# Layer-1 aggregation of the first GNN: next layer's fp16 scale computed during blocks 1 and 2 instead of before the last block, with adjacency turning split around it

A Trainium2 kernel in raw Bass, reviewed for correctness before it was run.

## The reference

~~~python
import numpy as np
import jax
import jax.numpy as jnp
def _softmax(x, axis=-1):
    return jax.nn.softmax(x, axis=axis)
def _gelu(x):
    return jax.nn.gelu(x, approximate=True)
def _silu(x):
    return jax.nn.silu(x)
def _sigmoid(x):
    return jax.nn.sigmoid(x)
def _layernorm(x, axis=-1, eps=1e-05):
    m = jnp.mean(x, axis=axis, keepdims=True)
    v = jnp.var(x, axis=axis, keepdims=True)
    return (x - m) / jnp.sqrt(v + eps)
def _scatter_add(tgt, idx, src, axis=0):
    return tgt.at[idx].add(src)
def _segment_sum(src, seg, n):
    return jax.ops.segment_sum(src, seg, n)
kernel_name = 'mk_gnn_ffn_d2_gnn_r16_5e4a3f'
def setup_inputs(seed: int=0):
    np.random.seed(seed)
    _w = jnp.asarray
    def _rec_inputs():
        import jax
        import jax.numpy as jnp
        _gk = jax.random.key(seed)
        x = -0.0003713 + 1 * jax.random.normal(jax.random.fold_in(_gk, 1), (3125, 256), jnp.float32)
        _s = jax.random.randint(jax.random.fold_in(_gk, 2), (25000,), 0, 3125, jnp.int32)
        _d = jax.random.randint(jax.random.fold_in(_gk, 3), (25000,), 0, 3125, jnp.int32)
        _loop = jnp.arange(3125, dtype=jnp.int32)
        src = jnp.concatenate([_s, _d, _loop])
        dst = jnp.concatenate([_d, _s, _loop])
        _o = jnp.argsort(dst, stable=True)
        src = src[_o]
        dst = dst[_o]
        return (x, src, dst)
    x, src, dst = _rec_inputs()
    def _L0_gnn_setup():
        import jax, jax.numpy as jnp
        import numpy as np
        N = 3125
        E = 25000
        DIMS = [(256, 512), (512, 512), (512, 256)]
        EPS = 1e-05
        def _sage_bn_relu(h, src, dst, Wl, bl, Wr, gamma, beta):
            agg = jax.ops.segment_sum(h[src], dst, num_segments=N)
            deg = jax.ops.segment_sum(jnp.ones((src.shape[0],), h.dtype), dst, num_segments=N)
            mean_agg = agg / jnp.maximum(deg, 1.0)[:, None]
            out = mean_agg @ Wl + bl + h @ Wr
            mu = out.mean(axis=0)
            var = out.var(axis=0)
            out = (out - mu) * jax.lax.rsqrt(var + EPS) * gamma + beta
            return jax.nn.relu(out)
        key = jax.random.key(seed)
        ks = jax.random.split(key, 2 + 3 * len(DIMS))
        inp = {}
        inp['x'] = jax.random.normal(ks[0], (N, DIMS[0][0]), jnp.float32)
        inp['edge_index'] = jax.random.randint(ks[1], (2, E), 0, N, dtype=jnp.int64)
        for i, (di, do) in enumerate(DIMS):
            s = 1.0 / np.sqrt(di)
            k0, k1, k2 = jax.random.split(ks[2 + i], 3)
            inp[f'Wl{i}'] = jax.random.uniform(k0, (di, do), jnp.float32, -s, s)
            inp[f'bl{i}'] = jax.random.uniform(k1, (do,), jnp.float32, -s, s)
            inp[f'Wr{i}'] = jax.random.uniform(k2, (di, do), jnp.float32, -s, s)
            inp[f'gamma{i}'] = jnp.ones((do,), jnp.float32)
            inp[f'beta{i}'] = jnp.zeros((do,), jnp.float32)
        return inp
    _L0_gnn_all = _L0_gnn_setup()
    _L0_gnn_in = {k: v for k, v in _L0_gnn_all.items() if k in ('Wl0', 'bl0', 'Wr0', 'gamma0', 'beta0', 'Wl1', 'bl1', 'Wr1', 'gamma1', 'beta1', 'Wl2', 'bl2', 'Wr2', 'gamma2', 'beta2')}
    del _L0_gnn_all
    def _L0_ffn_setup():
        import jax, jax.numpy as jnp
        import numpy as np
        DIM = 256
        H = 8
        D = 64
        G = 64
        INNER = H * D
        SCALE = D ** (-0.5)
        key = jax.random.key(seed)
        ks = jax.random.split(key, 12)
        B, N = (4, 1024)
        x = jax.random.normal(ks[0], (B, N, DIM), dtype=jnp.float32)
        s = lambda fan_in: 1.0 / np.sqrt(fan_in)
        W_fx = jax.random.normal(ks[1], (DIM, INNER), dtype=jnp.float32) * s(DIM)
        b_fx = jnp.zeros((INNER,), dtype=jnp.float32)
        W_x = jax.random.normal(ks[2], (DIM, INNER), dtype=jnp.float32) * s(DIM)
        b_x = jnp.zeros((INNER,), dtype=jnp.float32)
        A = jax.random.normal(ks[3], (G, D), dtype=jnp.float32)
        Q, _ = jnp.linalg.qr(A.T)
        W_slice = Q[:, :G].astype(jnp.float32)
        b_slice = jnp.zeros((G,), dtype=jnp.float32)
        W_q = jax.random.normal(ks[4], (D, D), dtype=jnp.float32) * s(D)
        W_k = jax.random.normal(ks[5], (D, D), dtype=jnp.float32) * s(D)
        W_v = jax.random.normal(ks[6], (D, D), dtype=jnp.float32) * s(D)
        W_out = jax.random.normal(ks[7], (INNER, DIM), dtype=jnp.float32) * s(INNER)
        b_out = jnp.zeros((DIM,), dtype=jnp.float32)
        temperature = jnp.ones((1, H, 1, 1), dtype=jnp.float32) * 0.5
        return {'x': x, 'W_fx': W_fx, 'b_fx': b_fx, 'W_x': W_x, 'b_x': b_x, 'W_slice': W_slice, 'b_slice': b_slice, 'W_q': W_q, 'W_k': W_k, 'W_v': W_v, 'W_out': W_out, 'b_out': b_out, 'temperature': temperature}
    _L0_ffn_all = _L0_ffn_setup()
    _L0_ffn_in = {k: v for k, v in _L0_ffn_all.items() if k in ('W_fx', 'b_fx', 'W_x', 'b_x', 'W_slice', 'b_slice', 'W_q', 'W_k', 'W_v', 'W_out', 'b_out', 'temperature')}
    del _L0_ffn_all
    def _L1_gnn_setup():
        import jax, jax.numpy as jnp
        import numpy as np
        N_NODES = 6250
        F_DIM = 256
        NNZ = 100000
        def _prelu(x, a):
            return jnp.where(x >= 0, x, a * x)
        def _hconv(x, W, b, src, dst, n):
            xt = x @ W
            ones = jnp.ones(src.shape, xt.dtype)
            D = jax.ops.segment_sum(ones, src, num_segments=n)
            B = jax.ops.segment_sum(ones, dst, num_segments=n)
            Dinv = jnp.where(D > 0, 1.0 / D, 0.0)
            Binv = jnp.where(B > 0, 1.0 / B, 0.0)
            m = jax.ops.segment_sum(xt[src], dst, num_segments=n) * Binv[:, None]
            out = jax.ops.segment_sum(m[dst], src, num_segments=n) * Dinv[:, None]
            return out + b
        key = jax.random.key(seed)
        k0, k1, k2, k3 = jax.random.split(key, 4)
        x = jax.random.normal(k0, (N_NODES, F_DIM), dtype=jnp.float32)
        edge_index = jax.random.randint(k1, (2, NNZ), 0, N_NODES, dtype=jnp.int32)
        scale = (2.0 / F_DIM) ** 0.5
        W1 = jax.random.normal(k2, (F_DIM, F_DIM), dtype=jnp.float32) * scale
        W2 = jax.random.normal(k3, (F_DIM, F_DIM), dtype=jnp.float32) * scale
        b1 = jnp.zeros((F_DIM,), jnp.float32)
        b2 = jnp.zeros((F_DIM,), jnp.float32)
        a = jnp.full((1,), 0.25, jnp.float32)
        return {'x': x, 'edge_index': edge_index, 'W1': W1, 'b1': b1, 'W2': W2, 'b2': b2, 'a': a}
    _L1_gnn_all = _L1_gnn_setup()
    _L1_gnn_in = {k: v for k, v in _L1_gnn_all.items() if k in ('W1', 'b1', 'W2', 'b2', 'a')}
    del _L1_gnn_all
    def _L1_ffn_setup():
        import jax, jax.numpy as jnp
        import numpy as np
        TOP_K = 2
        LN_EPS = 1e-05
        key = jax.random.key(seed)
        ks = jax.random.split(key, 8)
        B, S, D, E, H = (16, 1024, 256, 8, 1024)
        x = jax.random.normal(ks[0], (B, S, D), dtype=jnp.float32)
        Wr = jax.random.normal(ks[1], (D, E), dtype=jnp.float32) * 0.1
        br = jnp.zeros((E,), dtype=jnp.float32)
        ln_g = jnp.ones((E, D), dtype=jnp.float32)
        ln_b = jnp.zeros((E, D), dtype=jnp.float32)
        W1 = jax.random.normal(ks[2], (E, D, H), dtype=jnp.float32) * (1.0 / np.sqrt(D))
        b1 = jnp.zeros((E, H), dtype=jnp.float32)
        W2 = jax.random.normal(ks[3], (E, H, D), dtype=jnp.float32) * (1.0 / np.sqrt(H))
        b2 = jnp.zeros((E, D), dtype=jnp.float32)
        return {'x': x, 'Wr': Wr, 'br': br, 'ln_g': ln_g, 'ln_b': ln_b, 'W1': W1, 'b1': b1, 'W2': W2, 'b2': b2}
    _L1_ffn_all = _L1_ffn_setup()
    _L1_ffn_in = {k: v for k, v in _L1_ffn_all.items() if k in ('Wr', 'br', 'ln_g', 'ln_b', 'W1', 'b1', 'W2', 'b2')}
    del _L1_ffn_all
    return {'x': x, 'src': src, 'dst': dst, 'L0_gnn_Wl0': _L0_gnn_in['Wl0'], 'L0_gnn_bl0': _L0_gnn_in['bl0'], 'L0_gnn_Wr0': _L0_gnn_in['Wr0'], 'L0_gnn_gamma0': _L0_gnn_in['gamma0'], 'L0_gnn_beta0': _L0_gnn_in['beta0'], 'L0_gnn_Wl1': _L0_gnn_in['Wl1'], 'L0_gnn_bl1': _L0_gnn_in['bl1'], 'L0_gnn_Wr1': _L0_gnn_in['Wr1'], 'L0_gnn_gamma1': _L0_gnn_in['gamma1'], 'L0_gnn_beta1': _L0_gnn_in['beta1'], 'L0_gnn_Wl2': _L0_gnn_in['Wl2'], 'L0_gnn_bl2': _L0_gnn_in['bl2'], 'L0_gnn_Wr2': _L0_gnn_in['Wr2'], 'L0_gnn_gamma2': _L0_gnn_in['gamma2'], 'L0_gnn_beta2': _L0_gnn_in['beta2'], 'L0_ffn_W_fx': _L0_ffn_in['W_fx'], 'L0_ffn_b_fx': _L0_ffn_in['b_fx'], 'L0_ffn_W_x': _L0_ffn_in['W_x'], 'L0_ffn_b_x': _L0_ffn_in['b_x'], 'L0_ffn_W_slice': _L0_ffn_in['W_slice'], 'L0_ffn_b_slice': _L0_ffn_in['b_slice'], 'L0_ffn_W_q': _L0_ffn_in['W_q'], 'L0_ffn_W_k': _L0_ffn_in['W_k'], 'L0_ffn_W_v': _L0_ffn_in['W_v'], 'L0_ffn_W_out': _L0_ffn_in['W_out'], 'L0_ffn_b_out': _L0_ffn_in['b_out'], 'L0_ffn_temperature': _L0_ffn_in['temperature'], 'L1_gnn_W1': _L1_gnn_in['W1'], 'L1_gnn_b1': _L1_gnn_in['b1'], 'L1_gnn_W2': _L1_gnn_in['W2'], 'L1_gnn_b2': _L1_gnn_in['b2'], 'L1_gnn_a': _L1_gnn_in['a'], 'L1_ffn_Wr': _L1_ffn_in['Wr'], 'L1_ffn_br': _L1_ffn_in['br'], 'L1_ffn_ln_g': _L1_ffn_in['ln_g'], 'L1_ffn_ln_b': _L1_ffn_in['ln_b'], 'L1_ffn_W1': _L1_ffn_in['W1'], 'L1_ffn_b1': _L1_ffn_in['b1'], 'L1_ffn_W2': _L1_ffn_in['W2'], 'L1_ffn_b2': _L1_ffn_in['b2']}
def reference(x, src, dst, L0_gnn_Wl0, L0_gnn_bl0, L0_gnn_Wr0, L0_gnn_gamma0, L0_gnn_beta0, L0_gnn_Wl1, L0_gnn_bl1, L0_gnn_Wr1, L0_gnn_gamma1, L0_gnn_beta1, L0_gnn_Wl2, L0_gnn_bl2, L0_gnn_Wr2, L0_gnn_gamma2, L0_gnn_beta2, L0_ffn_W_fx, L0_ffn_b_fx, L0_ffn_W_x, L0_ffn_b_x, L0_ffn_W_slice, L0_ffn_b_slice, L0_ffn_W_q, L0_ffn_W_k, L0_ffn_W_v, L0_ffn_W_out, L0_ffn_b_out, L0_ffn_temperature, L1_gnn_W1, L1_gnn_b1, L1_gnn_W2, L1_gnn_b2, L1_gnn_a, L1_ffn_Wr, L1_ffn_br, L1_ffn_ln_g, L1_ffn_ln_b, L1_ffn_W1, L1_ffn_b1, L1_ffn_W2, L1_ffn_b2):
    import jax
    import jax.numpy as jnp
    def _L0_gnn_ref(x, edge_index, Wl0, bl0, Wr0, gamma0, beta0, Wl1, bl1, Wr1, gamma1, beta1, Wl2, bl2, Wr2, gamma2, beta2):
        import jax, jax.numpy as jnp
        import numpy as np
        N = 3125
        E = 25000
        DIMS = [(256, 512), (512, 512), (512, 256)]
        EPS = 1e-05
        def _sage_bn_relu(h, src, dst, Wl, bl, Wr, gamma, beta):
            agg = jax.ops.segment_sum(h[src], dst, num_segments=N)
            deg = jax.ops.segment_sum(jnp.ones((src.shape[0],), h.dtype), dst, num_segments=N)
            mean_agg = agg / jnp.maximum(deg, 1.0)[:, None]
            out = mean_agg @ Wl + bl + h @ Wr
            mu = out.mean(axis=0)
            var = out.var(axis=0)
            out = (out - mu) * jax.lax.rsqrt(var + EPS) * gamma + beta
            return jax.nn.relu(out)
        src, dst = (edge_index[0], edge_index[1])
        params = [(Wl0, bl0, Wr0, gamma0, beta0), (Wl1, bl1, Wr1, gamma1, beta1), (Wl2, bl2, Wr2, gamma2, beta2)]
        h = x
        for Wl, bl, Wr, g, b in params:
            h = _sage_bn_relu(h, src, dst, Wl, bl, Wr, g, b)
        return h
    def _L0_ffn_ref(x, W_fx, b_fx, W_x, b_x, W_slice, b_slice, W_q, W_k, W_v, W_out, b_out, temperature):
        import jax, jax.numpy as jnp
        import numpy as np
        DIM = 256
        H = 8
        D = 64
        G = 64
        INNER = H * D
        SCALE = D ** (-0.5)
        B, N, _ = x.shape
        fx_mid = (x @ W_fx + b_fx).reshape(B, N, H, D).transpose(0, 2, 1, 3)
        x_mid = (x @ W_x + b_x).reshape(B, N, H, D).transpose(0, 2, 1, 3)
        temp = jnp.clip(temperature, 0.1, 5.0)
        slice_weights = jax.nn.softmax((x_mid @ W_slice + b_slice) / temp, axis=-1)
        slice_norm = slice_weights.sum(axis=2)
        slice_token = jnp.einsum('bhnc,bhng->bhgc', fx_mid, slice_weights)
        slice_token = slice_token / (slice_norm[..., None] + 1e-05)
        q = slice_token @ W_q
        k = slice_token @ W_k
        v = slice_token @ W_v
        attn = jax.nn.softmax(jnp.einsum('bhgc,bhkc->bhgk', q, k) * SCALE, axis=-1)
        out_slice = jnp.einsum('bhgk,bhkc->bhgc', attn, v)
        out_x = jnp.einsum('bhgc,bhng->bhnc', out_slice, slice_weights)
        out_x = out_x.transpose(0, 2, 1, 3).reshape(B, N, INNER)
        return out_x @ W_out + b_out
    def _L1_gnn_ref(x, edge_index, W1, b1, W2, b2, a):
        import jax, jax.numpy as jnp
        import numpy as np
        N_NODES = 6250
        F_DIM = 256
        NNZ = 100000
        def _prelu(x, a):
            return jnp.where(x >= 0, x, a * x)
        def _hconv(x, W, b, src, dst, n):
            xt = x @ W
            ones = jnp.ones(src.shape, xt.dtype)
            D = jax.ops.segment_sum(ones, src, num_segments=n)
            B = jax.ops.segment_sum(ones, dst, num_segments=n)
            Dinv = jnp.where(D > 0, 1.0 / D, 0.0)
            Binv = jnp.where(B > 0, 1.0 / B, 0.0)
            m = jax.ops.segment_sum(xt[src], dst, num_segments=n) * Binv[:, None]
            out = jax.ops.segment_sum(m[dst], src, num_segments=n) * Dinv[:, None]
            return out + b
        src, dst = (edge_index[0], edge_index[1])
        n = x.shape[0]
        h = _prelu(_hconv(x, W1, b1, src, dst, n), a)
        h = _hconv(h, W2, b2, src, dst, n) + x
        return _prelu(h, a)
    def _L1_ffn_ref(x, Wr, br, ln_g, ln_b, W1, b1, W2, b2):
        import jax, jax.numpy as jnp
        import numpy as np
        TOP_K = 2
        LN_EPS = 1e-05
        B, S, D = x.shape
        N = B * S
        xt = x.reshape(N, D)
        logits = xt @ Wr + br
        probs = jax.nn.softmax(logits, axis=-1)
        top_p, top_idx = jax.lax.top_k(probs, TOP_K)
        weights = top_p / top_p.sum(axis=-1, keepdims=True)
        mu = xt.mean(axis=-1, keepdims=True)
        var = ((xt - mu) ** 2).mean(axis=-1, keepdims=True)
        xn = (xt - mu) * jax.lax.rsqrt(var + LN_EPS)
        xe = xn[None, :, :] * ln_g[:, None, :] + ln_b[:, None, :]
        h = jax.nn.gelu(jnp.einsum('end,edh->enh', xe, W1) + b1[:, None, :], approximate=False)
        y = jnp.einsum('enh,ehd->end', h, W2) + b2[:, None, :]
        y_tok = jnp.transpose(y, (1, 0, 2))
        sel = jnp.take_along_axis(y_tok, top_idx[:, :, None], axis=1)
        out = (weights[:, :, None] * sel).sum(axis=1)
        return out.reshape(B, S, D)
    edge_index = jnp.stack([src, dst])
    x = x + _L0_gnn_ref(_layernorm(x, axis=-1), edge_index, L0_gnn_Wl0, L0_gnn_bl0, L0_gnn_Wr0, L0_gnn_gamma0, L0_gnn_beta0, L0_gnn_Wl1, L0_gnn_bl1, L0_gnn_Wr1, L0_gnn_gamma1, L0_gnn_beta1, L0_gnn_Wl2, L0_gnn_bl2, L0_gnn_Wr2, L0_gnn_gamma2, L0_gnn_beta2)
    x = x + _L0_ffn_ref(_layernorm(x, axis=-1)[None], L0_ffn_W_fx, L0_ffn_b_fx, L0_ffn_W_x, L0_ffn_b_x, L0_ffn_W_slice, L0_ffn_b_slice, L0_ffn_W_q, L0_ffn_W_k, L0_ffn_W_v, L0_ffn_W_out, L0_ffn_b_out, L0_ffn_temperature)[0]
    x = x + _L1_gnn_ref(_layernorm(x, axis=-1), edge_index, L1_gnn_W1, L1_gnn_b1, L1_gnn_W2, L1_gnn_b2, L1_gnn_a)
    x = x + _L1_ffn_ref(_layernorm(x, axis=-1)[None], L1_ffn_Wr, L1_ffn_br, L1_ffn_ln_g, L1_ffn_ln_b, L1_ffn_W1, L1_ffn_b1, L1_ffn_W2, L1_ffn_b2)[0]
    return x
_drawn_inputs = setup_inputs
def setup_inputs(seed=0):
    import zlib
    import numpy as np
    out = dict(_drawn_inputs(seed))
    spreads = {'L0_gnn_gamma0': (1.0, 0.2),
     'L0_gnn_beta0': (0.0, 0.1),
     'L0_gnn_gamma1': (1.0, 0.2),
     'L0_gnn_beta1': (0.0, 0.1),
     'L0_gnn_gamma2': (1.0, 0.2),
     'L0_gnn_beta2': (0.0, 0.1),
     'L0_ffn_b_fx': (0.0, 0.1),
     'L0_ffn_b_x': (0.0, 0.591),
     'L0_ffn_b_slice': (0.0, 0.8),
     'L0_ffn_b_out': (0.0, 0.1),
     'L0_ffn_temperature': (0.5, 0.6),
     'L1_gnn_b1': (0.0, 0.1),
     'L1_gnn_b2': (0.0, 0.1),
     'L1_ffn_br': (0.0, 0.1),
     'L1_ffn_ln_g': (1.0, 0.2),
     'L1_ffn_ln_b': (0.0, 0.297),
     'L1_ffn_b1': (0.0, 0.307),
     'L1_ffn_b2': (0.0, 0.1)}
    factors = {'L0_gnn_bl0': 8.0,
     'L0_gnn_bl1': 8.0,
     'L0_gnn_bl2': 8.0,
     'L0_ffn_W_x': 6.377,
     'L0_ffn_W_slice': 6.522,
     'L0_ffn_W_q': 8.0,
     'L0_ffn_W_k': 8.0}
    for name, (base, spread) in spreads.items():
        noise = np.random.default_rng([zlib.crc32(name.encode()), seed]).standard_normal(out[name].shape)
        drawn = base * np.exp(spread * noise) if base else spread * noise
        out[name] = jnp.asarray(drawn.astype(out[name].dtype))
    for name, factor in factors.items():
        out[name] = (out[name] * factor).astype(out[name].dtype)
    return out
~~~

## The kernel before

This version passed the check below.

Parts that the change does not touch are left out, as marked.

~~~python
import concourse.bass as bass
from concourse import mybir
from contextlib import ExitStack, contextmanager
P = 128
N = 3125
EDGES = 53125
F = 256
HID = 512
T = -(-N // P)
TAIL = N - (T - 1) * P
BT = 5
NB = T // BT
BC = BT * P
TURNS = 3
XT = -(-TURNS * BT * BC // (2 * 256))
HB = BC // 2
LAST = N - (NB - 1) * BC - HB
EC = -(-EDGES // P)
GQ = 8
GE = GQ * P
NG = EC // GQ
RW = 512
ER = EC * P // RW
RQ = RW // P
LOOK = 4
GROUP = GQ * 16
AROW = T * BC
ZW = 2000
ASIZE = NB * P * AROW
EPS = 1e-5
LN_SCALE = 1024.0
BN_BOUND = 56.0
SCOL = 340
HEADS, DH, G = 8, 64, 64
EXPERTS, EH = 8, 1024
CAP = 256
CHUNKS = (2 * N + EXPERTS * (CAP - 1)) // CAP
SLOTS = CHUNKS * CAP
CT = CAP // P
SC = SLOTS // P
TR = 4 * P
EK = EH // P
EV = EK + 4
fp32, fp16, i32, u32 = mybir.dt.float32, mybir.dt.float16, mybir.dt.int32, mybir.dt.uint32
ALU, ACT, AX = mybir.AluOpType, mybir.ActivationFunctionType, mybir.AxisListType
class Order:
    def __init__(self, eng, sem):
        self.eng, self.sem, self.base, self.n, self.turn, self.per = eng, sem, 0, 0, None, 0
    def mark(self, ins):
        ins.then_inc(self.sem, 1)
        self.n += 1
    def settle(self):
        if self.turn is None:
            self.eng.wait_ge(self.sem, self.base + self.n)
# ... lines 55 to 72 left out
def build(nc, x, src, dst, w, out):
    ctx = ExitStack()
    with ctx:
        def sb(name, shape, dt=fp32):
            return ctx.enter_context(nc.sbuf_tensor(name, shape, dt))
        def sem(name):
            return ctx.enter_context(nc.semaphore(name))
        def dram(name, shape, dt):
            return nc.dram_tensor(name, shape, dt, kind="Internal").ap()
# ... lines 82 to 132 left out
        ps = ctx.enter_context(nc.psum_tensor("ps", [P, 8, 512], fp32))
# ... lines 134 to 314 left out
        DIMS = [(2, 4), (4, 4), (4, 2)]
        PASSES = [1, 2, 1]
        FIRST = [0, NB, 3 * NB, 4 * NB]
# ... lines 318 to 411 left out
        def _(pool):
# ... lines 413 to 465 left out
            pool.wait_ge(ent[1][5], NB * 8 + 1)
            pool.dma_start(wr3, w["L0_gnn_Wr2"].rearrange("(d p) f -> p d f", p=P)).then_inc(w2_in, 16)
            pool.dma_start(wl3, w["L0_gnn_Wl2"].rearrange("(d p) f -> p d f", p=P)).then_inc(w2_in, 16)
            pool.wait_ge(chunk_used[NB - 1], FIRST[3] + 1)
            pool.wait_ge(agg[2][0], 2 * NB + 2)
# ... lines 471 to 527 left out
        def _(act):
# ... lines 529 to 532 left out
            for l in range(3):
                act.sem_inc(ent[l][1], 1)
                act.sem_inc(ent[l][4], 1)
                act.sem_inc(ent[l][6], 1 if l == 0 else 4)
            act.wait_ge(zero_ready, 1)
            for b in range(NB):
# ... lines 539 to 555 left out
            def products_done(b, fo):
                rps, rdone = ent[0][5:7]
                wait(rps, b * 4 + (fo + 2))
                k = 2 * (fo % 2)
                nc.scalar.activation(two(tfeat[:, fo, nodes(b)]), ps[:, k:k + 2, 0:HB],
                                     ACT.Identity, bias=vec[0][:, 0, fo:fo + 1]).then_inc(rdone, 1)
            def half_nodes(b, h):
                return bass.ds(b * BC + h * HB, HB)
            def half_relu(l, b, h):
                nfo = DIMS[l][1]
                if not isinstance(b, int) or b > 0:
                    wait(ent[l][5], (b - 1) * (2 * nfo) + ((h + 1) * nfo + 1))
                for f in range(4):
                    nc.scalar.activation(feat[:, f, h * HB:(h + 1) * HB], tfeat[:, f, half_nodes(b, h)], ACT.Relu,
                                         bias=bn_k[:, 3, f:f + 1], scale=bn_k[:, 0, f:f + 1]).then_inc(ent[l][0], 1)
            def half_done(l, b, h, c=HB):
                nfo = DIMS[l][1]
                rps, rdone = ent[l][5:7]
                for fo in range(nfo):
                    n = h * nfo + fo
                    wait(rps, b * (2 * nfo) + (n + 2))
                    nc.scalar.activation(tfeat[:, fo, bass.ds(b * BC + h * HB, c)], ps[:, 4 + n % 4, 0:c],
                                         ACT.Identity, bias=vec[l][:, 0, fo:fo + 1]).then_inc(rdone, 1)
            ln_sqrt(1)
# ... lines 580 to 584 left out
            with act.Fori(0, NB) as b:
# ... lines 586 to 589 left out
                wait(rps, b * 4 + 1)
                nc.scalar.activation(feat[:, 0:2, :], ps[:, 0:4, :].rearrange("p (f k) c -> p f (k c)", f=2)[:, :, 0:BC], ACT.Copy).then_inc(tcopied, 1)
                for fo in range(4):
                    products_done(b, fo)
# ... lines 594 to 602 left out
            def store_turned(n):
                sb_, db, s = n // NB, n % NB, n % TURNS
                wait(ad_turned[s], 16 * BT * (n // TURNS + 1))
                act.dma_start(ad[:, sb_, db * BT * BC:(db + 1) * BT * BC], turned[s].rearrange("p i c -> p (i c)")).then_inc(ad_out[s], 16)
            def turn_adjacency(first, end):
                for n in range(first, end):
                    sb_, db, s = n // NB, n % NB, n % TURNS
                    if n >= TURNS:
                        wait(ad_out[s], 16 * (n // TURNS))
                    for j in range(BT):
                        t = sb_ * BT + j
                        act.dma_start_transpose(turned[s][:, :, j * P:(j + 1) * P], at[:, db, t * BC:(t + 1) * BC]).then_inc(ad_turned[s], 16)
                    if n >= 1:
                        store_turned(n - 1)
                if end == NB * NB:
                    store_turned(end - 1)
            for l in (1, 2):
                rows, hi, lo, tps, tcopied, rps, rdone = ent[l]
                nfo = DIMS[l][1]
                hh, _ = halves(HID)
                wait(bn_done, l)
                wait(sc_ready, l)
                def high_rows(b, tiles):
                    for i in tiles:
                        wait(tps, b * BT + (i + 2))
                        t = bass.ds(b * BT + i, 1)
                        if l == 1:
                            nc.scalar.activation(hh[:, t, :], ps[:, i % 4:i % 4 + 1, :], ACT.Copy, scale=scale_of(1)[:, 0:1]).then_inc(hi, 1)
                        else:
                            nc.scalar.activation(halves(F)[0][:, t, :], ps[:, i % 4:i % 4 + 1, 0:F], ACT.Copy, scale=scale_of(2)[:, 0:1]).then_inc(hi, 1)
                def enter_block(b, last):
                    half_relu(l, b, 1)
                    high_rows(b, (0, 1))
                    half_done(l, b, 0)
                    high_rows(b, (2, 3))
                    if not last:
                        half_relu(l, b + 1, 0)
                    high_rows(b, (4,))
                    half_done(l, b, 1, LAST if last else HB)
                half_relu(l, 0, 0)
                enter_block(0, False)
                with act.Fori(1, NB - 1) as b:
                    enter_block(b, False)
                enter_block(NB - 1, True)
                if l == 1:
                    turn_adjacency(0, NB * NB)
                    wait(c_sum, 1)
                    nc.scalar.activation(w3norm, ps[:, 7, SCOL - 1:SCOL], ACT.Sqrt, scale=float(HID)).then_inc(c_norm, 1)
                bn_sqrt(2 + l, nfo)
            rows, lo, tps = ent[3]
            wait(bn_done, 3)
            with act.Fori(0, NB) as b:
                wait(tps, b * BT + 1)
                for f in range(2):
                    nc.scalar.activation(feat[:, f, :], tfeat[:, f, nodes(b)], ACT.Relu,
                                         bias=bn_k[:, 3, f:f + 1], scale=bn_k[:, 0, f:f + 1]).then_inc(rows, 1)
            act.sem_inc(f_tcp, 1)
            act.sem_inc(f_swc, 2)
            for s in (conv[2], r_tcp, e_gelu):
                act.sem_inc(s, 1)
            ln_sqrt(5)
            def transposed_copy(b, i, tps, tcp, bank, columns, base=0):
                wait(tps, b * BT + (base + BT + i + 1))
                nc.scalar.activation(columns, ps[:, bank, 0:F].rearrange("p (f c) -> p f c", f=2), ACT.Copy).then_inc(tcp, 1)
            def f_copy(t, i):
                wait(f_tps, t + 1)
                nc.scalar.activation(feat[:, 0:2, i * P:(i + 1) * P], ps[:, 7, 0:F].rearrange("p (f c) -> p f c", f=2), ACT.Copy).then_inc(f_tcp, 1)
            def f_exps(t, i):
                wait(f_sub, t + 2)
                nc.scalar.activation(logit[:, i % 3, :], logit[:, i % 3, :], ACT.Exp).then_inc(f_exp, 1)
            def f_weights(t, i):
                wait(f_used, t + (BT + 1))
                nc.scalar.activation(tfeat[:, :, bass.ds(t * P, P)], ps[:, 2 + i % 2, :].rearrange("p (k c) -> p k c", k=4), ACT.Copy).then_inc(f_swc, 1)
            three_stages(act.Fori(1, NB), f_copy, f_exps, f_weights)
            wait(f_dve, 7)
            nc.scalar.activation(att, att, ACT.Exp, scale=DH ** -0.5).then_inc(f_act, 1)
            wait(f_swc, T + 2)
            with act.Fori(0, NB) as b:
                for i in range(BT):
                    wait(f_rps, b * BT + (i + 1))
                    nc.scalar.activation(feat[:, :, i * P:(i + 1) * P], tfeat[:, :, bass.ds(b * BC + i * P, P)], ACT.Copy).then_inc(f_slot, 1)
            ln_sqrt(6)
            wait(c_sum, 2)
            nc.scalar.activation(wnorm, ps[:, 7, 200:202], ACT.Sqrt, scale=float(F)).then_inc(c_norm, 1)
            def conv_rows(k):
                _, tps, tcp, xps, hi, _ = conv
                def copy(t, i):
                    wait(tps, t + (k * T + BT + 1))
                    nc.scalar.activation(feat[:, 0:2, i * P:(i + 1) * P], ps[:, i % 2, 0:F].rearrange("p (f c) -> p f c", f=2), ACT.Copy).then_inc(tcp, 1)
                def high(t, i):
                    wait(xps, t + (k * T + 1))
# ... lines 694 to 706 left out
            with act.Fori(0, NB) as b:
# ... lines 708 to 711 left out
                for i in range(BT):
                    transposed_copy(b, i, r_tps, r_tcp, 5 + i % 2, feat[:, 0:2, i * P:(i + 1) * P])
                wait(e_xn, b * BT + BT)
                act.dma_start(xn_rows[bass.ds(b * BC, BC), :].rearrange("(t p) d -> p t d", p=P), xn[:, blk, :]).then_inc(xn_stored, 16)
# ... lines 716 to 725 left out
        def _(dve):
            o = Order(dve, dve_order)
            V = nc.vector
# ... lines 729 to 734 left out
            def step(ins):
                o.mark(ins)
                o.settle()
            dve.wait_ge(edges_in, 16 * 6)
            step(V.tensor_scalar(eint[:, 2, :], eint[:, 0, :], 7, None, ALU.arith_shift_right))
            o.mark(V.tensor_copy(eflt[:, 0:3, :], eint[:, 0:3, :]))
            o.settle()
            step(V.tensor_scalar(eflt[:, 3, :], eflt[:, 1, :], float(BC), None, ALU.is_ge))
            for k in range(2, NB):
# ... lines 744 to 766 left out
            for d in range(2):
                V.tensor_tensor(wxs[:, d, :].rearrange("p (h g) -> p h g", h=HEADS), ps[:, 5 + d, :].rearrange("p (h g) -> p h g", h=HEADS),
                                rtemp.unsqueeze(2).to_broadcast([P, HEADS, G]), ALU.mult).then_inc(fold_dve, 1)
            o.settle()
            o.mark(V.tensor_tensor(slice_bias[:, :].rearrange("p (h g) -> p h g", h=HEADS), bias_raw.rearrange("p (h g) -> p h g", h=HEADS),
                                   rtemp[0:1, :].unsqueeze(2).to_broadcast([1, HEADS, G]), ALU.mult))
# ... lines 773 to 794 left out
            def normalized(dst_ap, t, rows=xrows):
                return V.tensor_scalar(dst_ap, rows[:, bass.ds(t, 1), :].rearrange("p o c -> p (o c)"), ln_mv[:, bass.ds(t, 1), 0], ln_r[:, bass.ds(t, 1)],
                                       ALU.subtract, ALU.mult)
            def half_scale(k, cols):
                own = scale_of(k)
                V.tensor_reduce(own[:, 2:3], amax[:, 0:cols], AX.X, ALU.max).then_inc(sc_col, 1)
                dve.wait_ge(sc_row, k)
                step(V.tensor_reduce(sc1[:, 0:1], ps[0:1, 7, SCOL:SCOL + P], AX.X, ALU.max))
# ... lines 803 to 806 left out
                V.reciprocal(own[:, 0:1], own[:, 1:2]).then_inc(sc_ready, 1)
            def bn_bound(l):
                o.mark(V.scalar_tensor_tensor(out=amax[:, 0:4], in0=vec[l][:, 1, :], scalar=-1.0, in1=vec[l][:, 1, :], op0=ALU.mult, op1=ALU.max))
                o.mark(V.scalar_tensor_tensor(out=amax[:, 4:8], in0=vec[l][:, 2, :], scalar=-1.0, in1=vec[l][:, 2, :], op0=ALU.mult, op1=ALU.max))
                o.settle()
                step(V.scalar_tensor_tensor(out=amax[:, 0:4], in0=amax[:, 0:4], scalar=BN_BOUND, in1=amax[:, 4:8], op0=ALU.mult, op1=ALU.add))
            def block_releases():
                o.mark(V.tensor_copy(row_group, row_group_i))
                for b in range(NB):
                    o.mark(V.scalar_tensor_tensor(out=ejunk[0][0:ER, 0:RW].rearrange("p (a c) -> p a c", a=RQ), in0=eflt[:, 3, :].rearrange("p (a c) -> p a c", a=RQ),
                                                  scalar=float(b), in1=ones[0:ER, :].unsqueeze(1).to_broadcast([ER, RQ, P]), op0=ALU.is_equal, op1=ALU.mult,
                                                  accum_out=in_block[:, b:b + 1]))
                    o.settle()
                step(V.tensor_scalar(in_block, in_block, 0.5, None, ALU.is_ge))
                V.tensor_scalar(in_block, in_block, row_group, None, ALU.mult).then_inc(keys_dve, 1)
# ... lines 822 to 832 left out
            def edges_of(i, first):
                for s in range(LOOK):
                    dve.wait_ge(krow_in[s], 16 * (i + 1) if first else i * 16 + 16)
                    g = i * LOOK + s
                    for q in range(GQ):
                        key1 = ekey[:, g * GQ + q:g * GQ + q + 1] if first else ekey[:, bass.ds(i * (LOOK * GQ) + s * GQ + q, 1)]
                        ins = V.scalar_tensor_tensor(out=ejunk[q], in0=krow[:, s, :], scalar=key1, in1=weight_ps[:, GE - P - q * P:2 * GE - P - q * P],
                                                     op0=ALU.is_equal, op1=ALU.mult, accum_out=ecount[:, s, q:q + 1])
                    ins.then_inc(compared, 1)
                    four = slice(g * GQ, g * GQ + GQ) if first else bass.ds(i * (LOOK * GQ) + s * GQ, GQ)
                    dve.wait_ge(compared, (s + 1) if first else i * LOOK + (s + 1))
                    step(V.scalar_tensor_tensor(out=eshift[:, s, :], in0=ecount[:, s, :], scalar=float(GE + 1), in1=espare[:, four], op0=ALU.is_ge, op1=ALU.mult))
                    o.mark(V.tensor_scalar(evalue[:, four], ecount[:, s, :], float(GE), None, ALU.min))
# ... lines 846 to 850 left out
            layernorm_stats(1)
            o.settle()
            block_releases()
            rows, hi, lo, tps, tcopied, rps, rdone = ent[0]
# ... lines 855 to 869 left out
            for l in range(3):
# ... lines 871 to 873 left out
                rdone = ent[l][6]
                dve.wait_ge(rdone, NB * 4 + 1 if l == 0 else NB * 2 * nfo + 4)
                inv = 1.0 / LN_SCALE if l == 0 else scale_of(l)[:, 1:2]
                def column_stats(b, fo, width):
                    dve.wait_ge(odone, b * nfo + (fo + 2))
                    for h in range(2):
                        c = HB if h == 0 else width
                        o.mark(V.bn_stats(bn_st[:, fo, bass.ds(b * 2 + h, 1), :].rearrange("p a s -> p (a s)"),
                                          tfeat[:, fo, bass.ds(b * BC + h * HB, c)]))
                def aggregated(b, width):
                    if l == 0:
                        dve.wait_ge(deg, b + 1)
                        d2 = two(deginv[:, nodes(b)])
                        step(V.tensor_scalar(d2, ps[:, 4:6, 0:HB], 1.0, None, ALU.max))
                        dve.nop(nofuse=True)
                        V.reciprocal(deginv[:, nodes(b)], deginv[:, nodes(b)]).then_inc(degdone, 1)
                        dve.wait_ge(degdone, b + 2)
                        if b == NB - 1:
                            step(V.memset(deginv[:, N:], 0.0))
                    if l < 2:
                        dve.wait_ge(ops, b * nfo + 1)
                    for k in range(np_):
                        for j in range(2):
                            if j == 0:
                                dve.wait_ge(first_summed, b * np_ + (FIRST[l] + k + 1))
                            else:
                                dve.wait_ge(chunk_used[NB - 1], b * np_ + (FIRST[l] + k + 2))
                            V.scalar_tensor_tensor(out=two(feat[:, 2 * k + j, :]), in0=ps[:, 2 * j:2 * j + 2, 0:HB], scalar=inv,
                                                   in1=two(deginv[:, nodes(b)]), op0=ALU.mult, op1=ALU.mult).then_inc(mean, 1)
                    for fo in range(nfo):
                        if l < 2:
                            dve.wait_ge(ops, b * nfo + (fo + 2))
                            k = 4 + 2 * (fo % 2)
                            V.tensor_tensor(two(tfeat[:, fo, nodes(b)]), ps[:, k:k + 2, 0:HB], two(tfeat[:, fo, nodes(b)]), ALU.add).then_inc(odone, 1)
                        else:
                            dve.wait_ge(mean, b * 2 + (fo + 3))
                            V.tensor_tensor(tfeat[:, fo, nodes(b)], feat[:, fo, :], tfeat[:, fo, nodes(b)], ALU.add).then_inc(odone, 1)
                        if fo >= 1:
                            column_stats(b, fo - 1, width)
                    column_stats(b, nfo - 1, width)
                def sum_tables(b, q):
                    n = b * NB + q
                    dve.wait_ge(chunk_in[q], 16 * (b + 1))
                    dve.wait_ge(odd_in[n % 2], 16 * (n // 2 + 1))
                    V.tensor_tensor(chunk_flat[q], chunk_flat[q], odd_chunk[n % 2], ALU.add).then_inc(tables_summed, 1)
                if l == 0:
                    dve.wait_ge(w0_in, 16 * 11)
                    bn_bound(0)
                    half_scale(1, 4)
                    for b in range(NB):
                        if b:
                            aggregated(b - 1, HB)
                        for q in range(NB):
                            sum_tables(b, q)
                else:
                    with o.loop(NB - 1, 2 * nfo) as b:
                        aggregated(b, HB)
                    if l == 1:
                        o.settle()
                        dve.wait_ge(w2_in, 32)
                        V.scalar_tensor_tensor(out=feat[:, :, :].rearrange("p a b -> p (a b)")[:, 0:1024], in0=wr[:, 1024:2048], scalar=1.0, in1=wr[:, 1024:2048],
                                               op0=ALU.mult, op1=ALU.mult, accum_out=w3square).then_inc(c_square, 1)
                        dve.wait_ge(c_square, 1)
                        dve.wait_ge(c_norm, 1)
                        bn_bound(1)
                        step(V.tensor_scalar(amax[:, 0:4], amax[:, 0:4], w3norm, None, ALU.mult))
                        half_scale(2, 4)
                aggregated(NB - 1, LAST)
                o.settle()
                for fo in range(nfo):
                    o.mark(V.bn_aggr(bn_mv[:, fo, :], bn_st[:, fo, :, :].rearrange("p a s -> p (a s)")))
                o.settle()
                V.tensor_scalar(bn_k[:, 0, 0:nfo], bn_mv[:, 0:nfo, 1], EPS, None, ALU.add).then_inc(ln_var, 1)
                dve.wait_ge(ln_std, 2 + l)
                step(V.reciprocal(bn_k[:, 2, 0:nfo], bn_k[:, 1, 0:nfo]))
                step(V.tensor_tensor(bn_k[:, 0, 0:nfo], bn_k[:, 2, 0:nfo], vec[l][:, 1, 0:nfo], ALU.mult))
                step(V.tensor_tensor(bn_k[:, 1, 0:nfo], bn_mv[:, 0:nfo, 0], bn_k[:, 0, 0:nfo], ALU.mult))
                V.tensor_tensor(bn_k[:, 3, 0:nfo], vec[l][:, 2, 0:nfo], bn_k[:, 1, 0:nfo], ALU.subtract).then_inc(bn_done, 1)
                if l == 0:
                    rows, hi, lo, tps, tcopied, rps, rdone = ent[1]
                    hh, hl = halves(HID)
                    dve.wait_ge(sc_ready, 1)
                    with dve.Fori(0, NB) as b:
                        for i in range(BT):
                            dve.wait_ge(hi, b * BT + (i + 2))
                            t = bass.ds(b * BT + i, 1)
                            V.scalar_tensor_tensor(out=hl[:, t, :], in0=ps[:, i % 4:i % 4 + 1, :], scalar=scale_of(1)[:, 0:1], in1=hh[:, t, :],
                                                   op0=ALU.mult, op1=ALU.subtract).then_inc(lo, 1)
                elif l == 1:
                    rows, hi, lo, tps, tcopied, rps, rdone = ent[2]
                    hh, hl = halves(F)
                    dve.wait_ge(sc_ready, 2)
                    with dve.Fori(0, NB) as b:
                        for i in range(BT):
                            dve.wait_ge(hi, b * BT + (i + 2))
                            t = bass.ds(b * BT + i, 1)
                            V.scalar_tensor_tensor(out=hl[:, t, :], in0=ps[:, i % 4:i % 4 + 1, 0:F], scalar=scale_of(2)[:, 0:1], in1=hh[:, t, :],
                                                   op0=ALU.mult, op1=ALU.subtract).then_inc(lo, 1)
                else:
                    rows, lo, tps = ent[3]
                    dve.wait_ge(x_in, 48)
                    def add_gnn(t, i):
                        dve.wait_ge(tps, t + 2)
                        r = bass.ds(t, 1)
                        V.tensor_tensor(xrows[:, r, :], ps[:, i % 4:i % 4 + 1, 0:F], xrows[:, r, :], ALU.add).then_inc(lo, 1)
                    def gnn_stats(t, i):
# ... lines 980 to 1059 left out
            for k in range(2):
                V.scalar_tensor_tensor(out=late[:, 1024:1536], in0=wr[:, 1024 + k * 512:1536 + k * 512], scalar=1.0, in1=wr[:, 1024 + k * 512:1536 + k * 512],
                                       op0=ALU.mult, op1=ALU.mult, accum_out=wsquare[:, k:k + 1]).then_inc(c_square, 1)
                dve.wait_ge(c_square, k + 2)
            dve.wait_ge(c_norm, 2)
            step(V.tensor_copy(amax[:, 0:1], wnorm[:, 0:1]))
            half_scale(3, 1)
# ... lines 1067 to 1258 left out
        def _(pe):
            M = nc.tensor.matmul
# ... lines 1261 to 1287 left out
            def products(b):
                rps, rdone = ent[0][5:7]
                for fo in range(4):
                    k = 2 * (fo % 2)
                    pe.wait_ge(rdone, b * 4 + (fo if fo >= 2 else 1))
                    for h in range(2):
                        for d in range(2):
                            ins = M(ps[:, k + h, 0:HB], wr2[:, d, fo * P:(fo + 1) * P], feat[:, d, h * HB:(h + 1) * HB], start=(d == 0), stop=(d == 1))
                    ins.then_inc(rps, 1)
            def half_products(l, b, h, weights, c=HB):
                nfo = DIMS[l][1]
                rps, rdone = ent[l][5:7]
                for fo in range(nfo):
                    n = h * nfo + fo
                    pe.wait_ge(rdone, b * (2 * nfo) + (n + 1))
                    for d in range(4):
                        ins = M(ps[:, 4 + n % 4, 0:c], weights[:, d, fo * P:(fo + 1) * P], feat[:, d, h * HB:h * HB + c], start=(d == 0), stop=(d == 3))
                    ins.then_inc(rps, 1)
            def enter_block(l, b, tile_rows, weights, last=HB):
                rows, _, lo = ent[l][0:3]
                for h, tiles in ((0, (0, 1)), (1, (2, 3, 4))):
                    pe.wait_ge(rows, b * 8 + (4 * h + 4))
                    for i in tiles:
                        pe.wait_ge(lo, b * BT + (2 if i == 4 else 1))
                        tile_rows(i)
                    half_products(l, b, h, weights, HB if h == 0 else last)
            pe.wait_ge(keys_dve, 3)
            nc.tensor.transpose(ps[0:NB, 0, 0:ER], in_block, ident[0:ER, 0:ER]).then_inc(fold_pe, 1)
# ... lines 1316 to 1321 left out
            with pe.Fori(0, NB) as b:
# ... lines 1323 to 1330 left out
                products(b)
            def nothing_between(q):
                pass
            def aggregate(l, b, k, width, last=HB, between=nothing_between):
                n = b * PASSES[l] + (FIRST[l] + k)
                hh, hl = halves(width)
                if l == 0:
                    pe.wait_ge(agg[0][2], b * 4 + 1)
                for q in range(NB):
                    if l == 0:
                        pe.wait_ge(tables_summed, b * NB + (q + 1))
                    else:
                        pe.wait_ge(chunk_in[q], n * 16 + 16)
                    order = [(s, f) for s in range(BT) for f in range(2)]
                    for s, f in (sorted(order, key=lambda sf: sf[1]) if q in (0, NB - 1) else order):
                        t = q * BT + s
                        if l == 0 and f == 0:
                            if t == 0:
                                pe.wait_ge(degdone, b + 1)
                            if s == 0:
                                for j in range(BT):
                                    for h, c in ((0, HB), (1, last)):
                                        ins = M(ps[:, 4 + h, 0:c], ones16[:, :], chunk[q][:, j, h * HB:h * HB + c],
                                                start=(t + j == 0), stop=(t + j == T - 1))
                                if q == NB - 1:
# ... lines 1356 to 1358 left out
                        for part in (hh, hl):
                            for h, c in ((0, HB), (1, last)):
                                ins = M(ps[:, 2 * f + h, 0:c], part[:, t, (2 * k + f) * P:(2 * k + f + 1) * P], chunk[q][:, s, h * HB:h * HB + c],
                                        start=(t == 0 and part is hh), stop=(t == T - 1 and part is hl))
                        if t == T - 1 and f == 0:
                            ins.then_inc(first_summed, 1)
                    ins.then_inc(chunk_used[q], 1)
                    between(q)
            def mean_products(l, b, nfi, nfo):
                mean, ops, odone = agg[l]
                pe.wait_ge(mean, (b + 1) * (2 * PASSES[l]) + 2)
                if l == 0:
                    pe.wait_ge(degdone, b + 2)
                for fo in range(nfo):
                    pe.wait_ge(odone, b * nfo + (fo if fo >= 2 else 1))
                    k = 4 + 2 * (fo % 2)
                    for h in range(2):
                        for d in range(nfi):
                            ins = M(ps[:, k + h, 0:HB], wl2[:, d, fo * P:(fo + 1) * P], feat[:, d, h * HB:(h + 1) * HB],
                                    start=(d == 0), stop=(d == nfi - 1))
                    ins.then_inc(ops, 1)
            def scale_across(k):
                pe.wait_ge(sc_col, k)
                M(ps[0:1, 7, SCOL:SCOL + P], scale_of(k)[:, 2:3], ident[:, :], start=True, stop=True).then_inc(sc_row, 1)
            def scale_spread(k):
                pe.wait_ge(sc_pow, k)
                M(ps[:, 7, SCOL + P:SCOL + P + 1], ones[0:1, :], sc1[:, 2:3], start=True, stop=True).then_inc(sc_all, 1)
            def half_scale(k):
                scale_across(k)
                scale_spread(k)
            pe.wait_ge(ent[0][1], T + 1)
            pe.wait_ge(ent[0][2], T + 1)
            pe.wait_ge(ent[0][6], NB * 4 + 1)
            pe.wait_ge(w0_in, 16 * 11)
            half_scale(1)
            with pe.Fori(0, NB - 1) as b:
                aggregate(0, b, 0, F)
                mean_products(0, b, 2, 4)
            aggregate(0, NB - 1, 0, F, LAST)
            mean_products(0, NB - 1, 2, 4)
            pe.wait_ge(agg[0][2], NB * 4 + 1)
            rows, hi, lo, tps, tcopied, rps, rdone = ent[1]
            pe.wait_ge(wr1_in, 16)
            pe.wait_ge(sc_ready, 1)
            def turned_rows(i):
                for f in range(4):
                    ins = nc.tensor.transpose(ps[:, i % 4, f * P:(f + 1) * P], feat[:, f, i * P:(i + 1) * P], ident[:, :])
                ins.then_inc(ent[1][3], 1)
            with pe.Fori(0, NB - 1) as b:
                enter_block(1, b, turned_rows, wr2)
            enter_block(1, NB - 1, turned_rows, wr2, LAST)
            pe.wait_ge(lo, T + 1)
            pe.wait_ge(rdone, NB * 8 + 4)
            pe.wait_ge(wl1_in, 16)
            with pe.Fori(0, NB - 1) as b:
                aggregate(1, b, 0, HID)
                aggregate(1, b, 1, HID)
                mean_products(1, b, 4, 4)
            def next_scale(q):
                if q == 1:
                    pe.wait_ge(w2_in, 32)
                    pe.wait_ge(c_square, 1)
                    M(ps[:, 7, SCOL - 1:SCOL], ones[:, :], w3square, start=True, stop=True).then_inc(c_sum, 1)
                elif q == 2:
                    scale_across(2)
                elif q == 3:
                    scale_spread(2)
            aggregate(1, NB - 1, 0, HID, LAST, next_scale)
            aggregate(1, NB - 1, 1, HID, LAST)
            mean_products(1, NB - 1, 4, 4)
            rows, hi, lo, tps, tcopied, rps, rdone = ent[2]
            pe.wait_ge(agg[1][2], NB * 4 + 1)
            pe.wait_ge(sc_ready, 2)
            def weighted_rows(i):
                for d in range(4):
                    ins = M(ps[:, i % 4, 0:F], feat[:, d, i * P:(i + 1) * P], wl3[:, d, :], start=(d == 0), stop=(d == 3))
                ins.then_inc(ent[2][3], 1)
            with pe.Fori(0, NB - 1) as b:
                enter_block(2, b, weighted_rows, wr3)
            enter_block(2, NB - 1, weighted_rows, wr3, LAST)
            pe.wait_ge(rdone, NB * 4 + 4)
            pe.wait_ge(lo, T + 1)
            with pe.Fori(0, NB - 1) as b:
                aggregate(2, b, 0, F)
            aggregate(2, NB - 1, 0, F, LAST)
            rows, lo, tps = ent[3]
            pe.wait_ge(agg[2][0], NB * 2 + 2)
            with pe.Fori(0, NB) as b:
                pe.wait_ge(rows, b * 2 + 2)
                for i in range(BT):
                    pe.wait_ge(lo, b * BT + (2 if i == 4 else 1))
                    for f in range(2):
                        ins = nc.tensor.transpose(ps[:, i % 4, f * P:(f + 1) * P], feat[:, f, i * P:(i + 1) * P], ident[:, :])
                    ins.then_inc(tps, 1)
            pe.sem_inc(f_used, BT)
            pe.sem_inc(f_rps, BT)
            pe.sem_inc(conv[1], BT)
            pe.sem_inc(r_tps, BT)
            pe.sem_inc(e_yps, 2)
            pe.wait_ge(f_dve, 1)
            pe.wait_ge(lo, T + 1)
            for k in range(2):
                M(ps[:, 4 + k, :], zero_row[:, 0:P], zero_row, start=True, stop=False)
            M(ps[:, 0, :], ones[0:1, :], slice_bias[:, :], start=True, stop=True).then_inc(f_lg, 1)
            def f_turn(t, i):
                pe.wait_ge(f_rows, t + 1)
                pe.wait_ge(f_tcp, t + 1)
                for f in range(2):
                    ins = nc.tensor.transpose(ps[:, 7, f * P:(f + 1) * P], urow[:, i, f * P:(f + 1) * P], ident[:, :])
                ins.then_inc(f_tps, 1)
            def f_logits(t, i):
                pe.wait_ge(f_tcp, t + 2)
                pe.wait_ge(f_sub, t + (2 - before(i)))
                for d in range(2):
                    ins = M(ps[:, i % 2, :], feat[:, d, i * P:(i + 1) * P], wxs[:, d, :], start=(d == 0), stop=(d == 1))
                ins.then_inc(f_lg, 1)
            def f_tokens(t, i):
# ... lines 1476 to 1521 left out
            with pe.Fori(0, NB) as b:
                for i in range(BT):
                    pe.wait_ge(f_slot, b * BT + (i + 1))
                    pe.wait_ge(f_x, b * BT + (2 if i == 4 else 1))
                    for k in range(4):
                        ins = M(ps[:, i % 4, 0:F], feat[:, k, i * P:(i + 1) * P], pmat[:, k, :], start=(k == 0), stop=(k == 3))
                    ins.then_inc(f_rps, 1)
            def turned(b, i, rows, tps, tcp, base=0):
# ... lines 1530 to 1549 left out
            pe.wait_ge(f_x, T + 1)
            pe.wait_ge(c_square, 3)
            M(ps[:, 7, 200:202], ones[:, :], wsquare, start=True, stop=True).then_inc(c_sum, 1)
            def conv_sums(b, c):
# ... lines 1554 to 1645 left out
_INS = ["x", "src", "dst"]
def kernel(**inputs):
# ... lines 1648 to 1653 left out
    for name, value in inputs.items():
        a = _np.ascontiguousarray(value)
        arrays[name] = a
        aps[name] = nc.dram_tensor(name, a.shape, _mybir.dt.from_np(a.dtype), kind="ExternalInput").ap()
    out = nc.dram_tensor("out", (N, F), _mybir.dt.float32, kind="ExternalOutput").ap()
# ... lines 1659 to 1663 left out
~~~

## The change

The scale for layer 2's half-precision rows needs the norm of `Wl2`, a bound from gamma and beta, and a cross-partition maximum. It was worked out just before the last layer-1 block, after all 25 adjacency tiles had been turned on the Activation queue. The change squares the weights after block 0, takes the norm during block 1 and settles the scale during block 2. Only `NB + 3` of the turns then precede the square root, and the other seventeen follow it. The PE and Vector loops over layer-1 blocks become Python loops so that the extra steps can sit in particular blocks.

~~~diff
--- before.py
+++ after.py
@@ -644,11 +644,12 @@
                 with act.Fori(1, NB - 1) as b:
                     enter_block(b, False)
                 enter_block(NB - 1, True)
                 if l == 1:
-                    turn_adjacency(0, NB * NB)
+                    turn_adjacency(0, NB + 3)
                     wait(c_sum, 1)
                     nc.scalar.activation(w3norm, ps[:, 7, SCOL - 1:SCOL], ACT.Sqrt, scale=float(HID)).then_inc(c_norm, 1)
+                    turn_adjacency(NB + 3, NB * NB)
                 bn_sqrt(2 + l, nfo)
             rows, lo, tps = ent[3]
             wait(bn_done, 3)
             with act.Fori(0, NB) as b:
@@ -924,21 +925,25 @@
                         if b:
                             aggregated(b - 1, HB)
                         for q in range(NB):
                             sum_tables(b, q)
+                elif l == 1:
+                    aggregated(0, HB)
+                    o.settle()
+                    dve.wait_ge(w2_in, 32)
+                    V.scalar_tensor_tensor(out=feat[:, :, :].rearrange("p a b -> p (a b)")[:, 0:1024], in0=wr[:, 1024:2048], scalar=1.0, in1=wr[:, 1024:2048],
+                                           op0=ALU.mult, op1=ALU.mult, accum_out=w3square).then_inc(c_square, 1)
+                    dve.wait_ge(c_square, 1)
+                    aggregated(1, HB)
+                    dve.wait_ge(c_norm, 1)
+                    bn_bound(1)
+                    step(V.tensor_scalar(amax[:, 0:4], amax[:, 0:4], w3norm, None, ALU.mult))
+                    half_scale(2, 4)
+                    for b in range(2, NB - 1):
+                        aggregated(b, HB)
                 else:
                     with o.loop(NB - 1, 2 * nfo) as b:
                         aggregated(b, HB)
-                    if l == 1:
-                        o.settle()
-                        dve.wait_ge(w2_in, 32)
-                        V.scalar_tensor_tensor(out=feat[:, :, :].rearrange("p a b -> p (a b)")[:, 0:1024], in0=wr[:, 1024:2048], scalar=1.0, in1=wr[:, 1024:2048],
-                                               op0=ALU.mult, op1=ALU.mult, accum_out=w3square).then_inc(c_square, 1)
-                        dve.wait_ge(c_square, 1)
-                        dve.wait_ge(c_norm, 1)
-                        bn_bound(1)
-                        step(V.tensor_scalar(amax[:, 0:4], amax[:, 0:4], w3norm, None, ALU.mult))
-                        half_scale(2, 4)
                 aggregated(NB - 1, LAST)
                 o.settle()
                 for fo in range(nfo):
                     o.mark(V.bn_aggr(bn_mv[:, fo, :], bn_st[:, fo, :, :].rearrange("p a s -> p (a s)")))
@@ -1409,24 +1414,25 @@
             enter_block(1, NB - 1, turned_rows, wr2, LAST)
             pe.wait_ge(lo, T + 1)
             pe.wait_ge(rdone, NB * 8 + 4)
             pe.wait_ge(wl1_in, 16)
-            with pe.Fori(0, NB - 1) as b:
-                aggregate(1, b, 0, HID)
-                aggregate(1, b, 1, HID)
-                mean_products(1, b, 4, 4)
-            def next_scale(q):
+            def next_square(q):
                 if q == 1:
                     pe.wait_ge(w2_in, 32)
                     pe.wait_ge(c_square, 1)
                     M(ps[:, 7, SCOL - 1:SCOL], ones[:, :], w3square, start=True, stop=True).then_inc(c_sum, 1)
+            def next_scale(q):
+                if q == 1:
+                    scale_across(2)
                 elif q == 2:
-                    scale_across(2)
-                elif q == 3:
                     scale_spread(2)
-            aggregate(1, NB - 1, 0, HID, LAST, next_scale)
-            aggregate(1, NB - 1, 1, HID, LAST)
-            mean_products(1, NB - 1, 4, 4)
+            for b in range(NB):
+                last = LAST if b == NB - 1 else HB
+                aggregate(1, b, 0, HID, last, next_square if b == 1 else next_scale if b == 2 else nothing_between)
+                aggregate(1, b, 1, HID, last)
+                if b == 1:
+                    pe.wait_ge(c_norm, 1)
+                mean_products(1, b, 4, 4)
             rows, hi, lo, tps, tcopied, rps, rdone = ent[2]
             pe.wait_ge(agg[1][2], NB * 4 + 1)
             pe.wait_ge(sc_ready, 2)
             def weighted_rows(i):
~~~

## The check

The check is the build for the chip, then a run in the instruction-level simulator with its race detector on. The run must end, and the outputs must be finite and agree with the reference within bounds. The ways it can end:

A. it passes
B. a data race: two accesses to the same memory (SBUF, PSUM or DRAM) that nothing orders, a PSUM bank conflict among them
C. a semaphore race: a wait that different increments can meet, or an increment or clear that is not ordered with a wait and can change what the wait sees
D. deadlock or hang: instructions wait on each other for ever, whether the build finds the cycle, the simulator stops, or the run times out
E. NaN or inf turns up in an output or on the way
F. wrong values: finite, but they differ from the reference by more than the check allows
G. a read of memory that was never written or still holds another tile's data, or an access out of bounds
H. the build refuses the kernel: no space, an operand or instruction that the hardware rules do not allow, or a check of the builder such as low-precision accumulation
I. the chip stops the program with an error

## The review, before the run

Constants: NB = 5, T = 25, HB = 320, LAST = 245, SCOL = 340. Layer 1 has two passes and nfo = 4.

**Bank 7, the norm.** `mean_products` uses banks 4 to 7, columns 0:320. `next_square` writes column 339 in `aggregate(1, 1, 0)` after q = 1, behind `pe.wait_ge(c_square, 1)`. The Vector engine raises `c_square` only after `aggregated(0, HB)` and `o.settle()`. By then the fo = 3 add, its last read of bank 7, has been waited for through `odone`.

The Activation engine then reads column 339. The next PE write to bank 7 is fo = 1 of `mean_products(1, 1)`, and the new `pe.wait_ge(c_norm, 1)` stands in front of it. That wait is needed, because the Vector engine now takes `c_norm` only after `aggregated(1, HB)`. Vector reads of bank 7 for block 1 wait on `ops`, so they follow too.

**Bank 7, the scale.** `scale_across(2)` runs in `aggregate(1, 2, 0)` at q = 1 and waits for `sc_col` 2. That increment follows all of `aggregated(1)` and the settles in `bn_bound`. `scale_spread(2)` at q = 2 waits for `sc_pow` 2, after the Vector maximum has been settled. The next PE write to bank 7 is in `mean_products(1, 2)`. It waits for `mean` increments that the Vector engine issues after `half_scale(2, 4)`. No accumulation group is open in bank 7 when these `start=True` matmuls clear its bits.

**`feat` as scratch.** The squares cover `feat` flat 0:1024. PE's last read is `mean_products(1, 0)`. `aggregated(0)` waits `ops` up to 0*4 + 5, which is the initial 1 plus four. `dve.wait_ge(c_square, 1)` precedes the means of block 1, which rewrite all four rows of `feat`. During the scratch write PE reads only the halves and chunks.

**Weights.** `wr[:, 1024:2048]` is refilled after `ent[1][5]` reaches 41, so every use of `wr2` has ended. Both readers wait `w2_in` 32.

**Deadlock.**
- `c_square` needs block 0 only.
- `c_sum` needs block 1, pass 0, q = 1. The Activation engine reaches that wait after eight turns, whose visible waits are only on its own DMAs.
- `c_norm` then frees `mean_products(1, 1)`, which lets `aggregated(1)` end.
- `sc_col`, `sc_row`, `sc_pow` and `sc_all` alternate at q = 1 and q = 2 of block 2. The Vector engine is inside `half_scale` then and owes PE nothing else.
- `first_summed` for block 1, pass 0 is 8 against the wait 2 + 5 + 1.

**The split turning.** The first call issues turns 0 to 7 and stores 0 to 6. The second starts at n = 8, waits `ad_out[2]` for 32 (stores 2 and 5), issues turn 8, then stores 7. The last call stores 24 because `end == NB * NB`. Counts on `ad_turned` and `ad_out` are unchanged.

**Order counters.** Each block marks eight `bn_stats`. Outside `o.loop` they add to `o.n`, as layer 0 already does with integer `b`. Layer 2 still takes the loop.

**Values.** `bn_bound(1)` depends only on gamma and beta, so computing it earlier gives the same scale. Layer 1 uses `scale_of(1)[:, 1:2]` as `inv`. The old code also ran a block after writing `scale_of(2)`, so the two do not overlap. `last` is HB for blocks 0 to 3 and LAST for block 4, as before.

**Least trust.** The sync stream and parts of the Pool stream are not shown. Turns 8 to 24 now depend on PE reaching block 1. A stream that waited for every `ad_out` before feeding `w2_in` or the chunks up to that point would close a cycle. The Pool lines visible around `w2_in` wait on `ent[1][5]` before and on `chunk_used` after, so this looks unlikely. The buffers of `w3square` and `w3norm` are also declared out of sight; `w3norm` now lives through `aggregated(1)`, which visibly writes only `feat`, `tfeat` and `bn_st`.

Chances: A 0.90, B 0.03, C 0.01, D 0.03, E 0.005, F 0.01, G 0.005, H 0.005, I 0.005.

Forecast: A

## The result

The version passed the check. It also gave the right result on a Trainium2 chip.

## An earlier try

An earlier version of this change failed with a data race:

~~~text
PsumBankConflict: PSUM bank conflict (core 0): PE WRITE(ps) and the earlier Activation READ(ps) both use PSUM bank 7, partitions 0-31, and nothing orders them: the earlier instruction is Activation instruction #241 and engine PE is only synchronized with Activation instructions through #205. Two engines may not access one 2048-byte PSUM bank within the same 32-partition quadrant at the same time, reads included and whether or not their bytes overlap (here partitions 0-127 on Activation and 0-127 on PE): the bank is one single-ported RAM per partition and the hardware does not arbitrate. On trn2 the NEFF runs to completion and NRT reports TRAINIUM_NC_ERROR_TYPE_PSUM_COLLISION (NRT_EXEC_COMPLETED_WITH_ERR, code 1004), a colliding read can return corrupted data and a colliding Activation or DVE write is mostly dropped; measured for every pairing of a PE write, an Activation read or write and a DVE read or write in one block, clean across quadrants and across banks. Order the two with a semaphore wait, or put them on different banks. (neuron-cc's scheduler fences such pairs, in a pass concourse does not run; Tile serializes the accesses to each PSUM bank.)
[cut]
~~~

From that version to this one:

~~~diff
--- before.py
+++ after.py
@@ -639,22 +639,22 @@
                         half_relu(l, b + 1, 0)
                     high_rows(b, (4,))
                     half_done(l, b, 1, LAST if last else HB)
                 half_relu(l, 0, 0)
                 enter_block(0, False)
                 with act.Fori(1, NB - 1) as b:
                     enter_block(b, False)
                 enter_block(NB - 1, True)
                 if l == 1:
-                    turn_adjacency(0, NB + 1)
+                    turn_adjacency(0, NB + 3)
                     wait(c_sum, 1)
                     nc.scalar.activation(w3norm, ps[:, 7, SCOL - 1:SCOL], ACT.Sqrt, scale=float(HID)).then_inc(c_norm, 1)
-                    turn_adjacency(NB + 1, NB * NB)
+                    turn_adjacency(NB + 3, NB * NB)
                 bn_sqrt(2 + l, nfo)
             rows, lo, tps = ent[3]
             wait(bn_done, 3)
             with act.Fori(0, NB) as b:
                 wait(tps, b * BT + 1)
                 for f in range(2):
                     nc.scalar.activation(feat[:, f, :], tfeat[:, f, nodes(b)], ACT.Relu,
                                          bias=bn_k[:, 3, f:f + 1], scale=bn_k[:, 0, f:f + 1]).then_inc(rows, 1)
             act.sem_inc(f_tcp, 1)
@@ -1423,18 +1423,20 @@
             def next_scale(q):
                 if q == 1:
                     scale_across(2)
                 elif q == 2:
                     scale_spread(2)
             for b in range(NB):
                 last = LAST if b == NB - 1 else HB
                 aggregate(1, b, 0, HID, last, next_square if b == 1 else next_scale if b == 2 else nothing_between)
                 aggregate(1, b, 1, HID, last)
+                if b == 1:
+                    pe.wait_ge(c_norm, 1)
                 mean_products(1, b, 4, 4)
             rows, hi, lo, tps, tcopied, rps, rdone = ent[2]
             pe.wait_ge(agg[1][2], NB * 4 + 1)
             pe.wait_ge(sc_ready, 2)
             def weighted_rows(i):
                 for d in range(4):
                     ins = M(ps[:, i % 4, 0:F], feat[:, d, i * P:(i + 1) * P], wl3[:, d, :], start=(d == 0), stop=(d == 3))
                 ins.then_inc(ent[2][3], 1)
             with pe.Fori(0, NB - 1) as b:
~~~

## Which parts matter

Each of these was run through the same check:

- the change without its part at lines 928 to 928 (from `else:`) of the kernel before: deadlocked ("DeadlockException: Deadlock detected! / simulate(): machine quiescent with 41 timeline(s) still parked — deadlock: /   core 0 I-10149: parked on DeviceAcquire { device: Engine { engine: PE, component: WAIT_STAGE }, role: OTHER, parts: DeviceParts { mask: 65535, mode: 0 } }")
- the change without its part at lines 931 to 940 (from `if l == 1:`) of the kernel before: passed the check

## Why

The change moves three handshakes from the last layer-1 block to blocks 1 and 2. Each needs bank 7 of `ps`, which `mean_products` also uses: for odd `fo`, `k = 4 + 2 * (fo % 2)` is 6, and the half `h = 1` lands in bank 7.

**The Activation read of the norm.** The square root reads `ps[:, 7, SCOL - 1:SCOL]`. PE's next write to bank 7 is in `mean_products(1, 1, 4, 4)`, at `fo` = 1. Before the change, the Vector engine waited for `c_norm` ahead of `half_scale(2, 4)` and `aggregated(NB - 1, LAST)`. PE's next write to bank 7 was then the matmul of `scale_across(2)`, whose `sc_col` came after the square root, and so did the `mean` increments of that block.

Now the Vector engine runs `aggregated(1, HB)` first and waits for `c_norm` afterwards. The `mean` values of block 1 no longer say anything about the square root. The direct wait `if b == 1: pe.wait_ge(c_norm, 1)` restores the order. Vector reads of bank 7 in block 1 follow it too, since they wait for `ops`.

The earlier try supports this point. It lacked that wait and failed with a conflict between "PE WRITE(ps) and the earlier Activation READ(ps)" on bank 7. It also differed in `turn_adjacency(0, NB + 1)`. Raising the count only places the read behind more work on the Activation stream; it orders nothing against PE. The two differences were not run separately, so the credit to the wait rests on the code.

**No cycle through the new wait.** In PE's code the matmul that raises `c_sum` comes at `q == 1` of `aggregate(1, 1, 0, ...)`, and the `c_norm` wait comes after both passes of that block. In the lines shown, the square root needs only `c_sum` and the Activation work before it. Had the wait stood ahead of `next_square`, PE would wait for a square root that waits for PE (not run).

**The square.** PE's norm matmul waits for `c_square`. The Vector engine raises it after `aggregated(0, HB)` and `o.settle()`, when its reads of bank 7 for block 0 and PE's reads of `feat` for that block are over. `dve.wait_ge(c_square, 1)` then keeps the means of block 1 from overwriting `feat` during the scratch write.

The run without the inserted Vector branch shows how much hangs on this. With the old block deleted too, layer 1 takes the plain loop and squares nothing. In PE's order, the `c_square` wait at `q == 1` of block 1's first pass precedes the `first_summed` increment of that pass. In the Vector order, block 1's wait for `first_summed` 8 precedes the next visible `c_square` increment. Each waits for the other. The deadlock report, which names PE's `WAIT_STAGE`, agrees.

**The scale.** `scale_across(2)` waits for `sc_col`, raised after `aggregated(1, HB)`. `scale_spread(2)` waits for `sc_pow`. `mean_products(1, 2, 4, 4)` waits for `mean` increments that follow `half_scale(2, 4)` in Vector order. In layer 1, aggregation itself writes only banks 0 to 3.

**The deleted block.** Keeping the old `if l == 1:` part also passed. Inside `else:`, after `elif l == 1:`, it can never run, so its removal is only tidying.

The passing run settles the streams that are left out above. It does not show how much earlier the scale is ready, or whether `NB + 3` turns is a better split than another.

## On a chip

The result states that this version also gave the right values on a Trainium2 chip, so correctness there does not rest on the simulator pass alone. The PSUM page of the Trainium skill says that the hardware does not arbitrate a bank collision, so the safety of the square root's read of bank 7 against PE's next write there rests on the `c_norm` wait in the code rather than on timing. Whether the move saves time on the chip is not shown.

## The review in hindsight

The forecast was right. The deciding step was "That wait is needed, because the Vector engine now takes `c_norm` only after `aggregated(1, HB)`." It noticed that moving the Vector wait had removed the indirect order from the square root through the Vector engine to PE's next write of bank 7, and it found the line that replaces it. The earlier try failed with a conflict on that bank between those two engines.

The deadlock list held as well. It started from "`c_square` needs block 0 only", and the run without the inserted Vector branch deadlocked once nothing in layer 1 raised `c_square`.

The least trust went to the streams out of sight, with the reason given that the visible Pool lines make a cycle unlikely. The passing run closed that doubt. No real flaw shows in the review.

## What to carry to other kernels

When a wait moves to a later place on one engine, list every other engine that was ordered through it indirectly, and give each a direct wait if the chain is broken. In PSUM, do this by bank and quadrant rather than by column: here, in the earlier try, a read of one column was reported in conflict with a PE write to the same bank, and the matmuls of `mean_products` write other columns of it. When a producer moves to another trip of a loop, check its consumers' waits and both engines' code order: here a run with the producer left out of layer 1 ended in a deadlock.
